# A change to a kernel

A Trainium2 kernel in raw Bass. Each change is traced through the code before it is run; then its result is given, and at the end why.

## The inputs

From the reference program:

~~~python
kernel_name = 'mk_cond_resid_d4_seqx_r4_c012d0'
~~~

The reference program's inputs, by name, type and shape:

~~~text
x: float32 [64, 64, 512]
itok_B_0_15: int32 [64]
itok_B_0_6: int32 [64]
itok_Bx257_0_4111: int32 [64, 257]
itok_B_37_3939: int32 [64]
itok_B_0_7: int32 [64]
fside_8xS_0: float32 [8, 64]
L0_cond_W: float32 [16, 512, 512]
L0_cond_b: float32 [16, 512]
L1_cond_W: float32 [512, 512]
L1_cond_A: float32 [8, 16, 512]
L1_cond_Bm: float32 [8, 512, 16]
L1_cond_scalings: float32 [8]
L2_cond_Wq: float32 [512, 512]
L2_cond_Wk: float32 [256, 512]
L2_cond_Wv: float32 [256, 512]
L2_cond_Wo: float32 [512, 512]
L2_cond_q_norm_scale: float32 [64]
L2_cond_k_norm_scale: float32 [64]
L2_cond_k_blocks: float32 [4112, 4, 16, 64]
L2_cond_v_blocks: float32 [4112, 4, 16, 64]
L3_cond_weights: float32 [8, 64, 64]
~~~

## The kernel

This version passes the check below. Parts that the changes do not touch are left out, as marked.

~~~python
import concourse.bass as bass
from concourse import mybir
from contextlib import ExitStack
F32 = mybir.dt.float32
F32R = mybir.dt.float32r
I32 = mybir.dt.int32
ALU = mybir.AluOpType
ACT = mybir.ActivationFunctionType
AX = mybir.AxisListType
NB, T, D = 64, 64, 512
P = 128
DC = D // P
NP = NB // 2
NE, NA, RANK, NS = 16, 8, 16, 8
H, G, HD = 8, 4, 64
GP = G // 2
BLK, NSLOT, NBLK = 16, 257, 4112
WIN = 256
NK = WIN + T
# ... lines 20 to 24 left out
PREP_STEP = NP - 22
# ... lines 26 to 28 left out
NONE = 60000
BIG = float(2.0 ** 100)
NEGLEN = WIN + WSLOT * BLK
# ... lines 32 to 40 stand in the diff
CS0 = TAB0 + 2 * 2 * 4 * 32
def build(nc, a):
    ctx = ExitStack()
    with ctx:
        def sb(name, shape, dt=F32, scope=ctx):
            return scope.enter_context(nc.sbuf_tensor(name, shape, dt))
        def sem(name):
            return ctx.enter_context(nc.semaphore(name))
        new_rows = nc.dram_tensor("new_rows", (NB * T, KVD), F32).ap()
        x2_dram = nc.dram_tensor("x2_dram", (NP, P, D), F32).ap()
        q_dram = nc.dram_tensor("q_dram", (NB, P, GP * P), F32).ap()
        writer = nc.dram_tensor("writer", (NBLK, BLK), I32).ap()
# ... lines 53 to 66 stand in the diff
        kvl_row = sb("kvl_row", [P, NB], I32)
        ad_row = sb("ad_row", [P, NB], I32)
        fcols = sb("fcols", [P, 12])
# ... lines 70 to 85 left out
        rows = [sb(f"rows{i}", [P, ROWLEN]) for i in range(2)]
# ... lines 87 to 95 left out
        kv = ring[:, :].rearrange("p (s c n) -> p s c n", s=KV_SLOTS, c=3)
# ... lines 97 to 113 left out
        with ExitStack() as first:
            w1_hi, w1_lo = (sb(n, [P, DC, D], F32R, first) for n in ("w1_hi", "w1_lo"))
            wqkv_hi, wqkv_lo = (sb(n, [P, DC, D + KVD], F32R, first) for n in ("wqkv_hi", "wqkv_lo"))
            lora_a = sb("lora_a", [P, DC, P], F32, first)
            lora_b = sb("lora_b", [P, D], F32, first)
            x1t = sb("x1t", [P, DC, P], F32, first)
# ... lines 120 to 135 stand in the diff
        sbias = sb("sbias", [P, 2, 1])
        ps = [ctx.enter_context(nc.psum_tensor(f"ps{i}", [P, 512], F32)) for i in range(8)]
        ps_l0, ps_t2, ps_t3, ps_t1, ps_q, ps_kv, ps_la, ps_l1 = ps
        ps_s, ps_kt, ps_pt, ps_pt2, ps_o, ps_x = ps[0:2], ps[2], ps[3:5], ps[5], ps[6], ps[7]
        ld_ids, ld_small, ld_w1, ld_wqkv, ld_late, ld_wo = (sem(n) for n in (
            "ld_ids", "ld_small", "ld_w1", "ld_wqkv", "ld_late", "ld_wo"))
        cols_i, win_idx_ready, win_loaded = sem("cols_i"), sem("win_idx_ready"), sem("win_loaded")
        dv = sem("dv")
        pool_set, gains_ready = sem("pool_set"), sem("gains_ready")
        runs_stored, runs_loaded, none_stored = sem("runs_stored"), sem("runs_loaded"), sem("none_stored")
        merged_ready, writer_stored, table_loaded = sem("merged_ready"), sem("writer_stored"), sem("table_loaded")
        rows_ready, idx_t, idx_ready = sem("rows_ready"), sem("idx_t"), sem("idx_ready")
        ld_in = [sem(f"ld_in{i}") for i in range(2)]
        ld_w0 = [sem(f"ld_w0{i}") for i in range(4)]
        l0_done, t1_done, la_done, h_done = sem("l0_done"), sem("t1_done"), sem("la_done"), sem("h_done")
        t2_done, qkv_done, t3_done = sem("t2_done"), sem("qkv_done"), sem("t3_done")
        x1_ready, xam_ready, x2_ready = sem("x1_ready"), sem("xam_ready"), sem("x2_ready")
        ss_ready, ab_ready = sem("ss_ready"), sem("ab_ready")
        wo_hi_ready, wo_lo_ready, othi_ready = sem("wo_hi_ready"), sem("wo_lo_ready"), sem("othi_ready")
        w_hi_ready, w1_lo_ready, wqkv_lo_ready = sem("w_hi_ready"), sem("w1_lo_ready"), sem("wqkv_lo_ready")
        x1hi_ready, x1lo_ready, x2hi_ready, x2lo_ready = (sem(n) for n in ("x1hi_ready", "x1lo_ready", "x2hi_ready", "x2lo_ready"))
        x1t_ready, qt_ready, sqv_ready = sem("x1t_ready"), sem("qt_ready"), sem("sqv_ready")
        xb_ready, tab_ready, rms_a, rms_ready = sem("xb_ready"), sem("tab_ready"), sem("rms_a"), sem("rms_ready")
        rot_sum, rot_ready = sem("rot_sum"), sem("rot_ready")
        st_x2 = [sem(f"st_x2{i}") for i in range(2)]
        st_kv = [sem(f"st_kv{i}") for i in range(2)]
        st_q = [sem(f"st_q{i}") for i in range(2)]
        ld_q = [sem(f"ld_q{i}") for i in range(4)]
        ld_pair = [sem(f"ld_pair{i}") for i in range(2)]
        g_old = [sem(f"g_old{i}") for i in range(KV_SLOTS)]
        g_new = [sem(f"g_new{i}") for i in range(KV_SLOTS)]
# ... lines 167 to 173 stand in the diff
        SMALL_DMAS = 10
        IN_DMAS = 6
        PAIR_DMAS = 5
        def loop(eng, step, slots, first, end, last):
            for n in range(first):
                step(n, n // slots, n % slots)
            with eng.Fori(first // slots, last // slots) as j:
                for s in range(slots):
                    step(j * slots + s, j, s)
            for n in range(last, end):
                step(n, n // slots, n % slots)
        def on(n, lag, count):
            return not isinstance(n, int) or 0 <= n - lag < count
        def wait(eng, semaphore, value):
            if not isinstance(value, int) or value > 0:
                eng.wait_ge(semaphore, value)
        waits_passed = {"pool": sem("pool_waits_passed"), "dve": sem("dve_waits_passed")}
# ... lines 191 to 196 left out
        def _(sp):
# ... lines 198 to 232 left out
            def phase_one(k, j, s):
                if on(k, 0, NP):
                    load_in(k, j, s)
                if on(k, 3, NP):
                    t = (s + 1) % 2
                    sp.wait_ge(x2_ready, k - 2)
                    sp.dma_start(x2_dram[bass.ds(k - 3, 1)].rearrange("o p d -> (o p) d"), x2[:, t, :]).then_inc(st_x2[t], 16)
                if on(k, 4, NP):
                    sp.wait_ge(rot_ready, k - 3)
                    sp.wait_ge(sqv_ready, k - 3)
# ... lines 243 to 250 stand in the diff
            sp.dma_start(tok_dram, tok1[0:NB, :]).then_inc(runs_stored, 16)
            sp.dma_start(blk_dram, win_f[0:NB, 1, 0:RUNS]).then_inc(runs_stored, 16)
# ... lines 253 to 255 left out
            sp.dma_start(tok_row.rearrange("p r o -> p (r o)"), tok_dram.rearrange("b n -> (b n)").partition_broadcast(P)).then_inc(
                runs_loaded, 16)
            sp.dma_start(blk_row[:, :], blk_dram.rearrange("b n -> (b n)").partition_broadcast(P)).then_inc(runs_loaded, 16)
            with sp.Fori(2, NP // 2) as j:
                for s in range(2):
                    phase_one(j * 2 + s, j, s)
            sp.wait_ge(merged_ready, 1)
            sp.dma_start(wo_stage, a["wo"]).then_inc(ld_wo, 16)
            for k in range(NP, NP + 4):
                phase_one(k, k // 2, k % 2)
            for s in range(2):
                sp.wait_ge(st_q[s], NP // 2 * 16)
                sp.wait_ge(st_x2[s], NP // 2 * 16)
            sp.wait_ge(pool_set, 3)
            def load_queries(b, s):
                wait(sp, s_done, b * G - 3 * G if not isinstance(b, int) or b >= 4 else 0)
                sp.dma_start(q_in[:, s, :, :].rearrange("p g m -> p (g m)"),
                             q_dram[bass.ds(b, 1)].rearrange("o p n -> (o p) n")).then_inc(ld_q[s], 16)
            for b in range(2):
                load_queries(b, b)
            def phase_two(b, j, s):
                if on(b, -2, NB):
                    load_queries(b + 2, (s + 2) % 4)
                if s % 2 == 0 and on(b, 6, NB):
                    k, t = (b // 2 if isinstance(b, int) else j * 2 + s // 2) - 3, 1 - s // 2
                    sp.wait_ge(x4_ready, k + 1)
                    sp.dma_start(a["out"][bass.ds(k, 1)].rearrange("o p d -> (o p) d"), x4[:, t, :]).then_inc(st_out[t], 16)
                if s % 2 == 0 and on(b, 2, NB):
                    k, t = (b // 2 if isinstance(b, int) else j * 2 + s // 2) - 1, 1 - s // 2
                    wait(sp, x4_ready, k - 1)
                    sp.dma_start(x2_in[:, t, :], x2_dram[bass.ds(k, 1)].rearrange("o p d -> (o p) d")).then_inc(ld_pair[t], 16)
# ... lines 287 to 299 left out
        def _(pool):
# ... lines 301 to 329 left out
            def phase_one(k, j, s):
                if on(k, 2, NP):
                    pool.wait_ge(ss_ready, k - 1)
                    nc.gpsimd.tensor_tensor(rms[:, s, :], ss[:, s, :], neg_half[:, :], ALU.pow).then_inc(rms_ready, 1)
                    pool.wait_ge(ab_ready, k - 1)
                    wait(pool, rot_ready, k - 2)
                    nc.gpsimd.tensor_tensor(rot[:, :, :], rot_a[:, :, :], rot_b[:, :, :], ALU.add).then_inc(rot_sum, 1)
                    pool.wait_ge(rot_sum, k - 1)
                    pool.wait_ge(rms_ready, k - 1)
                    wait(pool, t3_done, k - 3)
                    wait(pool, st_kv[s], 16 * (j - 1))
                    nc.gpsimd.tensor_tensor(q_rot[:, s, :].rearrange("p (g d) -> p g d", d=HD), rot[:, 0:8, :],
                                            rms[:, s, 0:8].unsqueeze(2).to_broadcast([P, 8, HD]), ALU.mult)
                    nc.gpsimd.tensor_tensor(kv_out[:, s, 0:256].rearrange("p (g d) -> p g d", d=HD), rot[:, 8:12, :],
                                            rms[:, s, 8:12].unsqueeze(2).to_broadcast([P, 4, HD]), ALU.mult).then_inc(rot_ready, 1)
                if on(k, -1, NP):
                    sum_x_bias(k + 1, j + s, 1 - s)
                if on(k, 0, NP):
                    wait(pool, ab_ready, k - 1)
                    nc.gpsimd.tensor_tensor(tab[:, s, :, :, :].rearrange("p w f n -> p w (f n)"),
                                            gains[:, :, :, :].rearrange("p w f n -> p w (f n)"),
                                            cs[:, s, :].unsqueeze(1).to_broadcast([P, 2, P]), ALU.mult).then_inc(tab_ready, 1)
                if isinstance(k, int) and k in SIDE:
# ... lines 353 to 366 stand in the diff
                    pool.wait_ge(pv_done, PV_INCS * (b - KV_SLOTS + 1))
# ... lines 368 to 373 stand in the diff
                                        in_offset=bass.IndirectOffsetOnAxis(ap=idx[0:OWN, b, 4:5], axis=0)).then_inc(g_new[s], 16)
                pool.wait_ge(g_old[s], 32 * (b // KV_SLOTS + 1))
                for c in range(2):
# ... lines 377 to 384 stand in the diff
                gather_new(b)
                if b + KV_AHEAD < NB:
                    gather_old(b + KV_AHEAD)
        @block.tensor
        def _(pe):
            def phase_one(k, j, s):
                r = 1 - s
                if on(k, 0, NP):
# ... lines 393 to 396 left out
                    for c in range(DC):
                        for h in range(2):
                            last = nc.tensor.matmul(ps_l0[T * h:T * h + T, :], xt[:, s, c, T * h:T * h + T],
                                                    w0[:, 2 * s + h, c * D:(c + 1) * D], start=(c == 0), stop=(c == DC - 1))
                    last.then_inc(l0_done, 1)
                if on(k, 1, NP):
                    pe.wait_ge(x2_ready, k)
                    wait(pe, x2lo_ready, k - 1)
                    for c in range(DC):
                        last = nc.tensor.transpose(ps_t2[:, c * P:(c + 1) * P], x2[:, r, c * P:(c + 1) * P], ident[:, :])
                    last.then_inc(t2_done, 1)
                if isinstance(k, int) and k == NP:
# ... lines 409 to 416 stand in the diff
                    wait(pe, qt_ready, k - 2)
                    for c in range(DC):
                        last = nc.tensor.transpose(ps_t3[:, c * P:(c + 1) * P], q_rot[:, s, c * P:(c + 1) * P], ident[:, :])
                    last.then_inc(t3_done, 1)
                if on(k, 0, NP):
# ... lines 422 to 425 left out
                    for c in range(DC):
                        last = nc.tensor.transpose(ps_t1[:, c * P:(c + 1) * P], x1[:, s, c * P:(c + 1) * P], ident[:, :])
                    last.then_inc(t1_done, 1)
                if on(k, 1, NP):
# ... lines 430 to 440 left out
                    for ps_out, n0 in ((ps_q, 0), (ps_kv, D)):
                        for c in range(DC):
                            nc.tensor.matmul(ps_out[:, :], x2t_lo[:, c, :], wqkv_hi[:, c, n0:n0 + D], start=False, stop=False)
                        for c in range(DC):
                            last = nc.tensor.matmul(ps_out[:, :], x2t_hi[:, c, :], wqkv_lo[:, c, n0:n0 + D], start=False, stop=(c == DC - 1))
                    last.then_inc(qkv_done, 1)
                if on(k, 0, NP):
                    pe.wait_ge(x1t_ready, k + 1)
                    wait(pe, xam_ready, k)
                    for c in range(DC):
                        last = nc.tensor.matmul(ps_la[:, 0:P], lora_a[:, c, :], x1t[:, c, :], start=(c == 0), stop=(c == DC - 1))
                    last.then_inc(la_done, 1)
# ... lines 453 to 463 left out
                    nc.tensor.matmul(ps_l1[:, :], xam[:, s, :], lora_b[:, :], start=False, stop=True).then_inc(h_done, 1)
            loop(pe, phase_one, 2, 4, NP + 2, NP)
            pe.wait_ge(idx_ready, 1)
            pe.wait_ge(x2_ready, NP)
# ... lines 468 to 482 stand in the diff
            def phase_two(b, j, s):
                r = (s - 1) % KV_SLOTS
# ... lines 485 to 487 left out
                def scores(g):
                    wait(pe, sm_ready, G * b + g - 1)
                    if g % 2 == 0:
# ... lines 491 to 522 stand in the diff
                        for n, (o_part, w_part) in enumerate(((ot_hi, wo_hi), (ot_hi, wo_lo), (ot_lo, wo_hi))):
                            last = nc.tensor.matmul(ps_x[:, :], o_part[:, pair_s, c, :], w_part[:, c, :],
                                                    start=(c == 0 and n == 0), stop=(c == DC - 1 and n == 2))
                    return last
                if on(b, 0, NB):
# ... lines 528 to 541 stand in the diff
                        pe.wait_ge(wo_hi_ready, 1)
                        pe.wait_ge(wo_lo_ready, 1)
                    wait(pe, x4_ready, pair)
                    project(range(DC // 2))
# ... lines 546 to 556 stand in the diff
                    nc.tensor.matmul(ps_x[:, :], bd[:, pair_s, :], x3[:, pair_s, :], start=True, stop=True).then_inc(l3_done, 1)
            loop(pe, phase_two, KV_SLOTS, KV_SLOTS, NB + 3, NB - KV_SLOTS)
        @block.scalar
        def _(act):
            act.wait_ge(ld_w1, 4 * 16)
            nc.scalar.activation(w1_hi[:, :, :], w1_stage, ACT.Copy).then_inc(w_hi_ready, 1)
            def phase_one(k, j, s):
                r = 1 - s
                if on(k, 1, NP):
                    act.wait_ge(t2_done, k)
                    wait(act, qkv_done, k - 1)
                    nc.scalar.activation(x2t_hi[:, :, :].rearrange("p c t -> p (c t)"), ps_t2[:, :], ACT.Copy).then_inc(x2hi_ready, 1)
                if on(k, 2, NP):
                    act.wait_ge(t3_done, k - 1)
                    wait(act, st_q[s], 16 * j - 16)
                    nc.scalar.activation(q_t[:, s, :, :, :], ps_t3[:, :].rearrange("p (c h t) -> p h c t", c=DC, h=2),
                                         ACT.Copy).then_inc(qt_ready, 1)
                if on(k, 0, NP):
                    act.wait_ge(t1_done, k + 1)
                    wait(act, h_done, k)
                    nc.scalar.activation(x1t_hi[:, :, :].rearrange("p c t -> p (c t)"), ps_t1[:, :], ACT.Copy).then_inc(x1hi_ready, 1)
                    nc.scalar.activation(x1t[:, :, :].rearrange("p c t -> p (c t)"), ps_t1[:, :], ACT.Copy).then_inc(x1t_ready, 1)
                if isinstance(k, int) and k == 0:
                    act.wait_ge(ld_wqkv, 3 * 16)
                    nc.scalar.activation(wqkv_hi[:, :, :], wqkv_stage, ACT.Copy).then_inc(w_hi_ready, 1)
                if on(k, 2, NP):
                    act.wait_ge(qt_ready, k - 1)
                    act.dma_start(q_dram[bass.ds(k * 2 - 4, 2)].rearrange("h p n -> p h n"),
                                  q_t[:, s, :, :, :].rearrange("p h c t -> p h (c t)")).then_inc(st_q[s], 16)
                if on(k, 1, NP):
                    act.wait_ge(qkv_done, k)
                    wait(act, ss_ready, k - 1)
                    nc.scalar.activation(sq[:, 0:8, :].rearrange("p g d -> p (g d)"), ps_q[:, :], ACT.Square)
                    nc.scalar.activation(sq[:, 8:12, :].rearrange("p g d -> p (g d)"), ps_kv[:, 0:256], ACT.Square)
                    wait(act, st_kv[r], 16 * (j - 1 + s))
                    nc.scalar.activation(kv_out[:, r, 256:512], ps_kv[:, 256:512], ACT.Copy).then_inc(sqv_ready, 1)
            loop(act, phase_one, 2, 4, NP + 2, NP)
# ... lines 594 to 600 stand in the diff
            nc.scalar.activation(wo_hi[:, :, :], wo_stage, ACT.Copy).then_inc(wo_hi_ready, 1)
            for p in range(GP):
                copy_keys(0, 0, p)
# ... lines 604 to 627 stand in the diff
                    copy_keys(b + 1, s + 1, 1)
# ... lines 629 to 635 stand in the diff
            loop(act, phase_two, 4, 4, NB + 1, NB - 4)
        @block.vector
        def _(dve):
            chain = [0]
            def link(ins):
                chain[0] += 1
# ... lines 642 to 648 stand in the diff
            link(V.tensor_scalar(icol[:, 3:4], icol[:, 2:3], 4, None, ALU.logical_shift_right))
            link(V.tensor_scalar(icol[:, 6:7], icol[:, 0:1], 4, None, ALU.logical_shift_right))
            link(V.tensor_tensor(icol[:, 4:5], icol[:, 3:4], fcols[:, BROW:BROW + 1], ALU.add))
            V.tensor_tensor(icol[:, 5:6], icol[:, 6:7], fcols[:, BROW:BROW + 1], ALU.add).then_inc(win_idx_ready, 1)
            link(V.tensor_scalar(scol[:, 1:2], icol[:, 0:1], float(WIN), None, ALU.is_ge))
            link(V.tensor_tensor(scol[:, 2:3], scol[:, 1:2], icol[:, 1:2], ALU.mult))
            link(V.scalar_tensor_tensor(icol[:, 7:8], icol[:, 0:1], float(WIN), scol[:, 2:3], ALU.min, ALU.add))
            for n in range(BITS):
                link(V.tensor_scalar(icol[:, 8:9], icol[:, 7:8], n, 1, ALU.logical_shift_right, ALU.bitwise_and))
                link(V.tensor_copy(bits[:, n:n + 1], icol[:, 8:9]))
            link(V.tensor_copy(scol[:, 3:4], icol[:, 1:2]))
            link(V.tensor_scalar(tmp1[:, :], mrow[:, :], scol[:, 3:4], None, ALU.subtract))
            link(V.tensor_scalar(tok1[:, :], tmp1[:, :], fcols[:, BCOL:BCOL + 1], None, ALU.add))
# ... lines 662 to 668 stand in the diff
                    link(V.tensor_scalar(gains[:, w, f, :], gain_in[:, w, 32 * half:32 * half + 32], g * sign, None, ALU.mult))
            V.tensor_copy(scol[:, 4:5], scol[:, 3:4]).then_inc(gains_ready, 1)
# ... lines 671 to 708 left out
            def shift_rows(part):
                for i in range(3 * part, 3 * part + 3):
                    n = BITS - 1 - i
                    size = NK + 2 ** n - 1
                    src, dst = rows[i % 2], rows[(i + 1) % 2]
# ... lines 714 to 727 stand in the diff
            for m in range(3):
                for part in range(MERGE_PARTS):
                    SIDE[PREP_STEP + MERGE_PARTS * m + part] = lambda m=m, part=part: merge_runs(m, part)
            def phase_one(k, j, s):
                r = 1 - s
                if on(k, 0, NP):
                    dve.wait_ge(l0_done, k + 1)
                    dve.wait_ge(xb_ready, k + 1)
                    wait(dve, t1_done, k - 1)
                    wait(dve, x2_ready, k - 1)
                    V.tensor_tensor(x1[:, s, :], ps_l0[:, :], xb[:, s, :], ALU.add).then_inc(x1_ready, 1)
                if on(k, 1, NP):
                    dve.wait_ge(x2hi_ready, k)
                    V.tensor_tensor(x2t_lo[:, :, :].rearrange("p c t -> p (c t)"), ps_t2[:, :],
                                    x2t_hi[:, :, :].rearrange("p c t -> p (c t)").bitcast(F32), ALU.subtract).then_inc(x2lo_ready, 1)
                if on(k, 0, NP):
                    dve.wait_ge(x1t_ready, k + 1)
                    V.tensor_tensor(x1t_lo[:, :, :], x1t[:, :, :], x1t_hi[:, :, :].bitcast(F32), ALU.subtract).then_inc(x1lo_ready, 1)
                if isinstance(k, int) and k in SIDE:
                    SIDE[k]()
                if on(k, 0, NP):
                    dve.wait_ge(la_done, k + 1)
                    wait(dve, h_done, k - 1)
                    V.tensor_tensor(xam[:, s, :].rearrange("p (h t) -> p h t", h=2), ps_la[:, 0:P].rearrange("p (h t) -> p h t", h=2),
                                    lora_mask[:, bass.ds(k * 2, 2)].unsqueeze(2).to_broadcast([P, 2, T]), ALU.mult).then_inc(xam_ready, 1)
                if on(k, 1, NP):
                    dve.wait_ge(sqv_ready, k)
                    wait(dve, rms_ready, k - 2)
                    V.tensor_reduce(ss[:, r, :], sq[:, :, :], AX.X, ALU.add).then_inc(rms_a, 1)
                    dve.wait_ge(rms_a, k)
                    V.tensor_scalar(ss[:, r, :], ss[:, r, :], 1.0 / HD, EPS, ALU.mult, ALU.add).then_inc(ss_ready, 1)
                    dve.wait_ge(tab_ready, k)
                    wait(dve, rot_sum, k - 1)
                    for w, src, g0, n in ((0, ps_q, 0, 8), (1, ps_kv, 8, 4)):
                        u = src[:, 0:n * HD].rearrange("p (g d) -> p g d", d=HD)
                        t = tab[:, r, w, :, :]
                        V.tensor_tensor(rot_a[:, g0:g0 + n, :], u, t[:, 0:2, :].rearrange("p f n -> p (f n)").unsqueeze(1).to_broadcast(
                            [P, n, HD]), ALU.mult)
                        V.tensor_tensor(rot_b[:, g0:g0 + n, 0:32], u[:, :, 32:64], t[:, 2, :].unsqueeze(1).to_broadcast([P, n, 32]), ALU.mult)
                        last = V.tensor_tensor(rot_b[:, g0:g0 + n, 32:64], u[:, :, 0:32], t[:, 3, :].unsqueeze(1).to_broadcast([P, n, 32]),
                                               ALU.mult)
                    last.then_inc(ab_ready, 1)
                if on(k, 0, NP):
                    dve.wait_ge(h_done, k + 1)
                    wait(dve, t2_done, k - 1)
                    wait(dve, st_x2[s], 16 * j)
                    V.tensor_tensor(x2[:, s, :], ps_l1[:, :], x1[:, s, :], ALU.add).then_inc(x2_ready, 1)
# ... lines 775 to 791 stand in the diff
                    V.tensor_tensor(ot_lo[:, t, :, T * h:T * h + T], ps_o[:, 0:2 * P].rearrange("p (c t) -> p c t", c=2 * GP),
                                    ot_hi[:, t, :, T * h:T * h + T].bitcast(F32), ALU.subtract).then_inc(ot_ready, 1)
                turn = s % 2 == 0 and on(b, 4, NB)
                pair, pair_s = (b // 2 if isinstance(b, int) else j * 2 + s // 2) - 2, s // 2
# ... lines 796 to 821 stand in the diff
                    dve.wait_ge(ld_pair[pair_s], PAIR_DMAS * 16 * j)
                    V.tensor_tensor(x3[:, pair_s, :], ps_x[:, :], x2_in[:, pair_s, :], ALU.add).then_inc(x3_ready, 1)
# ... lines 824 to 827 left out
                if turn:
# ... lines 829 to 831 left out
                    V.scalar_tensor_tensor(x4[:, pair_s, :], ps_x[:, :], sbias[:, pair_s, 0:1], x3[:, pair_s, :],
                                           ALU.add, ALU.add).then_inc(x4_ready, 1)
            loop(dve, phase_two, 4, 8, NB + 3, NB - 4)
def kernel(x, itok_B_0_15, itok_B_0_6, itok_Bx257_0_4111, itok_B_37_3939, itok_B_0_7, fside_8xS_0, L0_cond_W, L0_cond_b,
# ... lines 836 to 840 left out
    A = np.ascontiguousarray
# ... lines 842 to 850 left out
    arrays = {
# ... lines 852 to 867 left out
        "wv": A(np.asarray(L2_cond_Wv).reshape(G * HD, DC, P).transpose(2, 1, 0)),
        "wo": A(wo.reshape(P, DC, D)),
        "kvrows": A(kvrows),
        "w3": A(np.asarray(L3_cond_weights)),
        "b3": A(np.asarray(fside_8xS_0)[:, :, None]),
# ... lines 873 to 883 stand in the diff
    angle = np.arange(NSLOT * BLK, dtype=np.float32)[:, None] * inv.astype(np.float32)
    cos, sin = np.cos(angle).astype(np.float32), np.sin(angle).astype(np.float32)
    arrays.update({
        "fcols": fcols,
# ... lines 888 to 895 stand in the diff
    aps = {n: nc.dram_tensor("in_" + n, v.shape, mybir.dt.from_np(v.dtype), kind="ExternalInput").ap() for n, v in arrays.items()}
    aps["out"] = nc.dram_tensor("out", (NP, P, D), F32, kind="ExternalOutput").ap()
    build(nc, aps)
    r = run_bass_kernel_spmd(nc, [{"in_" + n: v for n, v in arrays.items()}], core_ids=[0])
    return r.results[0]["out"].reshape(NB, T, D)
~~~

## The check

Each version is built for the chip and then run in the instruction-level simulator with its race detector on. The run must end, and the outputs must be finite and agree with the reference within bounds. A version can fail by a data race, a semaphore race, a deadlock, NaN or inf, wrong values, a read of memory that it has not written, or a refusal by the build. The simulator fills memory that was never written with NaN and refuses most reads of bytes that still belong to an earlier tile.

## Change 1, to the kernel above

~~~diff
--- before.py
+++ after.py
@@ -32,9 +32,10 @@
 BITS = 9
 ROWLEN = NK + 2 ** BITS
 KV_SLOTS = 8
-KV_AHEAD = 2
-PV_INCS = 2
-OWN = T
+KV_AHEAD = 4
+KV_EARLY = 2
+PV_INCS = 1
+OWN = P
 XT0 = 4 * DC * D
 ROT0 = XT0 + 2 * DC * P
 TAB0 = ROT0 + 3 * 12 * HD
@@ -53,14 +54,13 @@
         tok_dram = nc.dram_tensor("tok_dram", (NB, RUNS * BLK), F32).ap()
         blk_dram = nc.dram_tensor("blk_dram", (NB, RUNS), F32).ap()
         ident = sb("ident", [P, P])
-        band = sb("band", [P, NK])
-        neg_iota = sb("neg_iota", [P, NK])
+        iota = sb("iota", [P, WIN])
         gains = sb("gains", [P, 2, 4, 32])
         gain_in = sb("gain_in", [P, 2, HD])
         ids_sb = sb("ids_sb", [1, 3, NB], I32)
         lora_mask = sb("lora_mask", [P, NB])
         neg_half = sb("neg_half", [P, 12])
-        thr = sb("thr", [P, NB])
+        first_key = sb("first_key", [P, NB])
         idx = sb("idx", [P, NB, 5], I32)
         scol = sb("scol", [P, 24])
         icol = sb("icol", [P, 16], I32)
@@ -120,16 +120,16 @@
             x1t_hi, x1t_lo, x2t_hi, x2t_lo = (sb(n, [P, DC, P], F32R, first) for n in ("x1t_hi", "x1t_lo", "x2t_hi", "x2t_lo"))
         q_in = sb("q_in", [P, 4, GP, P])
         wo_hi, wo_lo = (sb(n, [P, DC, D], F32R) for n in ("wo_hi", "wo_lo"))
-        kt = sb("kt", [P, 2, GP, NK])
+        kt = sb("kt", [P, 2, GP, T + NK])
         big = sb("big", [P, 2 * 2 * G * NK])
         sm = big[:, 0:2 * G * NK].rearrange("p (s g n) -> p s g n", s=2, g=G)
-        prob = big[:, 2 * G * NK:].rearrange("p (s g n) -> p s g n", s=2, g=G)
-        mask = sb("mask", [P, 2, NK])
+        prob = big[:, 2 * G * NK:].rearrange("p (s n) -> p s n", s=2)
+        mask = sb("mask", [P, 2, T + NK])
         neg_max = sb("neg_max", [P, 2, G])
         row_sum = sb("row_sum", [P, 2, G])
         recip = sb("recip", [P, 2, G])
         pt = sb("pt", [P, 2, 2, 2, P])
-        pt2 = sb("pt2", [T, 2, 2, P])
+        pt2 = sb("pt2", [P, 2, P])
         ot_hi, ot_lo = (sb(n, [P, 2, DC, P], F32R) for n in ("ot_hi", "ot_lo"))
         x2_in, x3, x4 = x_in, bias_in, x1
         bd = sb("bd", [P, 2, P])
@@ -167,7 +167,7 @@
         s_done, kt_done, pt_done, pv_done = sem("s_done"), sem("kt_done"), sem("pt_done"), sem("pv_done")
         wo_done, l3_done = sem("wo_done"), sem("l3_done")
         mask_ready, sm_ready, recip_ready = sem("mask_ready"), sem("sm_ready"), sem("recip_ready")
-        pt_ready, pt2_ready, ot_ready = sem("pt_ready"), sem("pt2_ready"), sem("ot_ready")
+        pt0_ready, pt1_ready, pt2_ready, ot_ready = sem("pt0_ready"), sem("pt1_ready"), sem("pt2_ready"), sem("ot_ready")
         x3_ready, x4_ready = sem("x3_ready"), sem("x4_ready")
         e_ready, kt_ready, prob_ready = sem("e_ready"), sem("kt_ready"), sem("prob_ready")
         st_out = [sem(f"st_out{i}") for i in range(2)]
@@ -243,8 +243,10 @@
                     sp.dma_start(new_rows[bass.ds((k - 4) * P, P), :], kv_out[:, s, :]).then_inc(st_kv[s], 16)
             for k in range(2, 4):
                 phase_one(k, k // 2, k % 2)
-            sp.dma_start(band[:, :], a["band"]).then_inc(ld_late, 16)
-            sp.dma_start(neg_iota[:, :], a["negiota"]).then_inc(ld_late, 16)
+            sp.dma_start(iota[:, :], a["iota"].partition_broadcast(P)).then_inc(ld_late, 16)
+            for s in range(2):
+                sp.dma_start(mask[:, s, 0:T], a["own"]).then_inc(ld_late, 16)
+                sp.dma_start(mask[:, s, NK:], a["own"]).then_inc(ld_late, 16)
             sp.wait_ge(pool_set, 1)
             sp.dma_start(writer.rearrange("n o -> (n o)").rearrange("(p m) -> p m", p=P), none_i[:, :]).then_inc(none_stored, 16)
             sp.wait_ge(cols_i, 1)
@@ -353,14 +355,6 @@
                     SIDE[k]()
             sum_x_bias(0, 0, 0)
             pool.wait_ge(gains_ready, 1)
-            loop(pool, phase_one, 2, 4, NP + 2, PREP_STEP)
-            pool.wait_ge(idx_ready, 1)
-            pool.wait_ge(l0_done, NP)
-            pool.wait_ge(h_done, NP)
-            pool.wait_ge(qkv_done, NP)
-            nc.gpsimd.memset(bd[:, :, :], 0.0).then_inc(pool_set, 1)
-            pool.wait_ge(rot_ready, NP)
-            pool.wait_ge(tab_ready, NP)
             def gather_old(b):
                 s = b % KV_SLOTS
                 if b >= KV_SLOTS:
@@ -368,6 +362,19 @@
                 for c in range(2):
                     pool.indirect_dma_start(out=kv[:, s, c, :], out_offset=None, in_=a["kvrows"],
                                             in_offset=bass.IndirectOffsetOnAxis(ap=idx[:, b, c:c + 1], axis=0)).then_inc(g_old[s], 16)
+            loop(pool, phase_one, 2, 4, NP + 1, PREP_STEP)
+            pool.wait_ge(idx_ready, 1)
+            pool.wait_ge(l0_done, NP)
+            for b in range(KV_EARLY):
+                gather_old(b)
+            phase_one(NP + 1, (NP + 1) // 2, (NP + 1) % 2)
+            for b in range(KV_EARLY, KV_AHEAD):
+                gather_old(b)
+            pool.wait_ge(h_done, NP)
+            pool.wait_ge(qkv_done, NP)
+            nc.gpsimd.memset(bd[:, :, :], 0.0).then_inc(pool_set, 1)
+            pool.wait_ge(rot_ready, NP)
+            pool.wait_ge(tab_ready, NP)
             def gather_new(b):
                 s = b % KV_SLOTS
                 pool.indirect_dma_start(out=kv[0:OWN, s, 2, :], out_offset=None, in_=new_rows,
@@ -377,8 +384,6 @@
                     pool.indirect_dma_start(out=kv[:, s, c, :], out_offset=None, in_=new_rows,
                                             in_offset=bass.IndirectOffsetOnAxis(ap=idx[:, b, 2 + c:3 + c], axis=0),
                                             bounds_check=NB * T - 1, oob_is_err=False).then_inc(g_new[s], 16)
-            for b in range(KV_AHEAD):
-                gather_old(b)
             for s in range(2):
                 pool.wait_ge(st_kv[s], NP // 2 * 16)
             for b in range(NB):
@@ -409,8 +414,7 @@
                     pe.wait_ge(rows_ready, 1)
                     pe.wait_ge(x1hi_ready, NP)
                     for c in range(3):
-                        n = P if c < 2 else T
-                        last = nc.tensor.transpose(ps_t1[0:n, c * P:(c + 1) * P], rows[1][:, c * P:c * P + n], ident[:, :])
+                        last = nc.tensor.transpose(ps_t1[:, c * P:(c + 1) * P], rows[1][:, c * P:(c + 1) * P], ident[:, :])
                     last.then_inc(idx_t, 1)
                 if on(k, 2, NP):
                     pe.wait_ge(rot_ready, k - 1)
@@ -468,15 +472,15 @@
             pe.wait_ge(ab_ready, NP)
             pe.wait_ge(sqv_ready, NP)
             pe.wait_ge(qt_ready, NP)
-            pe.wait_ge(ld_late, 2 * 16)
+            own_kt = ps_kt[:, 0:T + NK].rearrange("p (n t) -> p n t", t=T)[:, 0::5, :]
             def transpose_keys(b, j, s, p):
                 if p == 0:
                     pe.wait_ge(g_old[s], 32 * (j + 1))
                     pe.wait_ge(g_new[s], 48 * (j + 1))
                 wait(pe, kt_ready, 2 * b + p)
-                for c in range(3):
-                    n = P if c < 2 else T
-                    last = nc.tensor.transpose(ps_kt[:, c * P:c * P + n], kv[0:n, s, c, p * P:(p + 1) * P], ident[0:n, 0:n])
+                for c in range(2):
+                    nc.tensor.transpose(ps_kt[:, T + c * P:T + (c + 1) * P], kv[:, s, c, p * P:(p + 1) * P], ident[:, :])
+                last = nc.tensor.transpose(own_kt, kv[:, s, 2, p * P:(p + 1) * P], ident[:, :])
                 last.then_inc(kt_done, 1)
             for p in range(GP):
                 transpose_keys(0, 0, 0, p)
@@ -491,32 +495,38 @@
                         pe.wait_ge(kt_ready, 2 * b + g // 2 + 1)
                     if g == 0:
                         pe.wait_ge(ld_q[s % 4], 16 * (j * 2 + s // 4 + 1))
-                    r0 = HD * (g % 2)
-                    nc.tensor.matmul(ps_s[g % 2][:, 0:NK], q_in[r0:r0 + HD, s % 4, g // 2, :], kt[r0:r0 + HD, s % 2, g // 2, :],
+                    r0, k0 = HD * (g % 2), T * (1 - g % 2)
+                    nc.tensor.matmul(ps_s[g % 2][:, 0:NK], q_in[r0:r0 + HD, s % 4, g // 2, :], kt[r0:r0 + HD, s % 2, g // 2, k0:k0 + NK],
                                      start=True, stop=True).then_inc(s_done, 1)
-                def transpose_probs(p):
-                    pe.wait_ge(prob_ready, G * b - G + 2 * p + 2)
-                    wait(pe, pt_ready, 2 * b - 3 + p)
-                    wait(pe, pt2_ready, 2 * b - 2 + p)
-                    for q in range(2):
-                        for c in range(3):
-                            n = P if c < 2 else T
-                            dst = ps_pt[p][:, (q * 2 + c) * P:(q * 2 + c + 1) * P] if c < 2 else \
-                                ps_pt2[0:T, (p * 2 + q) * P:(p * 2 + q + 1) * P]
-                            last = nc.tensor.transpose(dst, prob[:, r % 2, 2 * p + q, c * P:c * P + n], ident[:, :])
+                def transpose_probs():
+                    for p, copied in ((0, pt0_ready), (1, pt1_ready)):
+                        pe.wait_ge(prob_ready, G * b - G + 2 * p + 2)
+                        wait(pe, copied, b - 1)
+                        for q in range(2):
+                            for c in range(2):
+                                last = nc.tensor.transpose(ps_pt[p][:, (q * 2 + c) * P:(q * 2 + c + 1) * P],
+                                                           prob[:, r % 2, (5 * p + 3 * q + c) * P:(5 * p + 3 * q + c + 1) * P], ident[:, :])
+                        last.then_inc(pt_done, 1)
+                    wait(pe, pt2_ready, b - 1)
+                    for p in range(GP):
+                        last = nc.tensor.transpose(ps_pt2[:, p * P:(p + 1) * P], prob[:, r % 2, (5 * p + 2) * P:(5 * p + 3) * P], ident[:, :])
                     last.then_inc(pt_done, 1)
-                def values(p):
-                    pe.wait_ge(pt_ready, 2 * b - 1 + p)
-                    pe.wait_ge(pt2_ready, 2 * b - 1 + p)
-                    if p == 0:
-                        wait(pe, ot_ready, b - 1)
-                    for c in range(3):
-                        n = P if c < 2 else T
+                def values():
+                    pe.wait_ge(pt0_ready, b)
+                    pe.wait_ge(pt1_ready, b)
+                    wait(pe, ot_ready, b - 1)
+                    for p in range(GP):
+                        for c in range(2):
+                            for q in range(2):
+                                v0 = G * HD + (2 * p + q) * HD
+                                nc.tensor.matmul(ps_o[HD * q:HD * q + HD, p * P:(p + 1) * P], kv[:, r, c, v0:v0 + HD], pt[:, p, q, c, :],
+                                                 start=(c == 0 and p == 0), stop=False, skip_group_check=True)
+                    pe.wait_ge(pt2_ready, b)
+                    for p in range(GP):
                         for q in range(2):
-                            rhs = pt[:, p, q, c, :] if c < 2 else pt2[:, p, q, :]
                             v0 = G * HD + (2 * p + q) * HD
-                            last = nc.tensor.matmul(ps_o[HD * q:HD * q + HD, p * P:(p + 1) * P], kv[0:n, r, c, v0:v0 + HD], rhs,
-                                                    start=(c == 0), stop=(c == 2))
+                            last = nc.tensor.matmul(ps_o[HD * q:HD * q + HD, p * P:(p + 1) * P], kv[T * q:T * q + T, r, 2, v0:v0 + HD],
+                                                    pt2[T * q:T * q + T, p, :], start=False, stop=(p == GP - 1), skip_group_check=True)
                     last.then_inc(pv_done, 1)
                 def project(chunks):
                     for c in chunks:
@@ -528,14 +538,12 @@
                     scores(0)
                     scores(1)
                 if on(b, 1, NB):
-                    transpose_probs(0)
+                    transpose_probs()
                 if on(b, 0, NB):
                     scores(2)
                     scores(3)
                 if on(b, -1, NB):
                     transpose_keys(b + 1, j + (s == KV_SLOTS - 1), (s + 1) % KV_SLOTS, 0)
-                if on(b, 1, NB):
-                    transpose_probs(1)
                 if first_half:
                     pe.wait_ge(ot_ready, 2 * pair + 2)
                     if isinstance(b, int) and b == 3:
@@ -546,11 +554,9 @@
                 if second_half:
                     project(range(DC // 2, DC)).then_inc(wo_done, 1)
                 if on(b, 1, NB):
-                    values(0)
+                    values()
                 if on(b, -1, NB):
                     transpose_keys(b + 1, j + (s == KV_SLOTS - 1), (s + 1) % KV_SLOTS, 1)
-                if on(b, 1, NB):
-                    values(1)
                 if second_half:
                     pe.wait_ge(x3_ready, pair + 1)
                     pe.wait_ge(ld_pair[pair_s], PAIR_DMAS * 16 * (j * 2 + s // 4))
@@ -594,7 +600,7 @@
             def copy_keys(b, s, p):
                 act.wait_ge(kt_done, 2 * b + p + 1)
                 wait(act, s_done, G * b - G if not isinstance(b, int) or b >= 2 else 0)
-                nc.scalar.activation(kt[:, s % 2, p, :], ps_kt[:, 0:NK], ACT.Copy).then_inc(kt_ready, 1)
+                nc.scalar.activation(kt[:, s % 2, p, :], ps_kt[:, 0:T + NK], ACT.Copy).then_inc(kt_ready, 1)
             act.wait_ge(ld_wo, 16)
             act.wait_ge(h_done, NP)
             act.wait_ge(qkv_done, NP)
@@ -604,24 +610,24 @@
             def phase_two(b, j, s):
                 def exps(g):
                     act.wait_ge(sm_ready, G * b + g + 1)
-                    wait(act, pt_done, 2 * b - 2)
-                    nc.scalar.activation(prob[:, s % 2, g, :], sm[:, s % 2, g, :], ACT.Exp, bias=neg_max[:, s % 2, g:g + 1],
+                    wait(act, pt_done, 3 * b - 3)
+                    nc.scalar.activation(prob[:, s % 2, g * NK:(g + 1) * NK], sm[:, s % 2, g, :], ACT.Exp, bias=neg_max[:, s % 2, g:g + 1],
                                          scale=-1.0, accum_out=row_sum[:, s % 2, g:g + 1]).then_inc(e_ready, 1)
-                def copy_own(p):
-                    act.wait_ge(pt_done, 2 * b - 1 + p)
-                    wait(act, pv_done, 2 * b - 3 + p)
-                    nc.scalar.activation(pt2[:, p, :, :].rearrange("p q t -> p (q t)"),
-                                         ps_pt2[0:T, p * 2 * P:(p + 1) * 2 * P], ACT.Copy).then_inc(pt2_ready, 1)
+                def copy_second():
+                    act.wait_ge(pt_done, 3 * b - 1)
+                    wait(act, pv_done, b - 1)
+                    nc.scalar.activation(pt[:, 1, :, :, :].rearrange("p q c t -> p (q c t)"), ps_pt[1][:, :], ACT.Copy).then_inc(pt1_ready, 1)
+                def copy_own():
+                    act.wait_ge(pt_done, 3 * b)
+                    nc.scalar.activation(pt2[:, :, :].rearrange("p q t -> p (q t)"), ps_pt2[:, 0:GP * P], ACT.Copy).then_inc(pt2_ready, 1)
                 if on(b, 0, NB):
                     exps(0)
                     exps(1)
                 if on(b, 1, NB):
-                    copy_own(0)
+                    copy_second()
+                    copy_own()
                 if on(b, 0, NB):
                     exps(2)
-                if on(b, 1, NB):
-                    copy_own(1)
-                if on(b, 0, NB):
                     exps(3)
                 if on(b, -1, NB):
                     copy_keys(b + 1, s + 1, 0)
@@ -629,7 +635,7 @@
                 if on(b, 1, NB):
                     pair = (b - 1) // 2 if isinstance(b, int) else j * 2 + (s - 1) // 2
                     h = (s - 1) % 2
-                    act.wait_ge(pv_done, 2 * b)
+                    act.wait_ge(pv_done, b)
                     wait(act, wo_done, pair - 1)
                     nc.scalar.activation(ot_hi[:, ((s - 1) % 4) // 2, :, T * h:T * h + T],
                                          ps_o[:, 0:2 * P].rearrange("p (c t) -> p c t", c=2 * GP), ACT.Copy).then_inc(othi_ready, 1)
@@ -642,7 +648,7 @@
                 ins.then_inc(dv, 1)
                 dve.wait_ge(dv, chain[0])
             V = nc.vector
-            BCOL, ACOL, BROW, R0 = 0, 1, 2, 3
+            BCOL, ACOL, BROW, R0, TCOL = 0, 1, 2, 3, 6
             dve.wait_ge(ld_small, SMALL_DMAS * 16)
             link(V.tensor_scalar(icol[:, 1:2], icol[:, 0:1], BLK - 1, None, ALU.bitwise_and))
             link(V.tensor_scalar(icol[:, 2:3], icol[:, 0:1], float(WIN), 0.0, ALU.subtract, ALU.max))
@@ -662,7 +668,8 @@
             link(V.scalar_tensor_tensor(tok1[:, :], tmp1[:, :], 0.0, tok1[:, :], ALU.is_ge, ALU.mult))
             link(V.scalar_tensor_tensor(tok1[:, :], tmp1[:, :], float(T - 1), tok1[:, :], ALU.is_le, ALU.mult))
             link(V.tensor_scalar(lora_mask[:, :], ad_row[:, :], fcols[:, ACOL:ACOL + 1], scol[:, 0:1], ALU.is_equal, ALU.mult))
-            link(V.tensor_scalar(thr[:, :], kvl_row[:, :], -BIG, BIG * WIN, ALU.mult, ALU.add))
+            link(V.tensor_scalar(first_key[:, :], kvl_row[:, :], -1.0, float(WIN), ALU.mult, ALU.add))
+            link(V.tensor_scalar(first_key[:, :], first_key[:, :], fcols[:, TCOL:TCOL + 1], None, ALU.max))
             link(V.tensor_scalar(gain_in[:, :, :], gain_in[:, :, :], 1.0, None, ALU.add))
             for w, g in ((0, -1.0 / 16.0), (1, 1.0)):
                 for f, half, sign in ((0, 0, 1.0), (1, 1, 1.0), (2, 1, -1.0), (3, 0, 1.0)):
@@ -714,14 +721,14 @@
                     link(V.tensor_tensor(shifted[:, 0:size], src[:, 2 ** n:2 ** n + size], src[:, 0:size], ALU.subtract))
                     link(V.scalar_tensor_tensor(dst[:, 0:size], shifted[:, 0:size], bits[:, n:n + 1], src[:, 0:size], ALU.mult, ALU.add))
                 if part == 2:
+                    link(V.tensor_copy(rows[1][:, NK:NK + T], rows[1][:, WIN:NK]))
                     V.tensor_copy(scol[:, 7:8], scol[:, 3:4]).then_inc(rows_ready, 1)
             def take_indices():
                 dve.wait_ge(idx_t, 1)
                 tview = ps_t1[:, :].rearrange("p (c w b) -> p c w b", c=4, w=2)
                 for c, w, col in ((0, 0, 0), (1, 0, 1), (0, 1, 2), (1, 1, 3)):
                     V.tensor_copy(idx[:, :, col], tview[:, c, w, :])
-                V.memset(idx[T:P, :, 4], 0)
-                V.tensor_copy(idx[0:T, :, 4], tview[0:T, 2, 1, :]).then_inc(idx_ready, 1)
+                V.tensor_copy(idx[:, :, 4], tview[:, 2, 1, :]).then_inc(idx_ready, 1)
             SIDE = {2: take_tables, ROW_STEP: make_rows, NP: take_indices}
             for part in range(3):
                 SIDE[ROW_STEP + 1 + part] = lambda part=part: shift_rows(part)
@@ -775,17 +782,17 @@
             loop(dve, phase_one, 2, 4, NP + 2, PREP_STEP)
             def make_mask(b, s):
                 wait(dve, sm_ready, G * b - G)
-                V.scalar_tensor_tensor(mask[:, s % 2, :], neg_iota[:, :], thr[:, bass.ds(b, 1)], band[:, :],
-                                       ALU.add, ALU.max).then_inc(mask_ready, 1)
-            dve.wait_ge(ld_late, 2 * 16)
+                V.tensor_scalar(mask[:, s % 2, T:NK], iota[:, :], first_key[:, bass.ds(b, 1)], BIG,
+                                ALU.is_lt, ALU.mult).then_inc(mask_ready, 1)
+            dve.wait_ge(ld_late, 5 * 16)
             make_mask(0, 0)
             dve.wait_ge(wo_hi_ready, 1)
             V.tensor_tensor(wo_lo[:, :, :], wo_stage, wo_hi[:, :, :].bitcast(F32), ALU.subtract).then_inc(wo_lo_ready, 1)
             def phase_two(b, j, s):
-                def copy_probs(p):
-                    dve.wait_ge(pt_done, 2 * b - 1 + p)
-                    wait(dve, pv_done, 2 * b - 3 + p)
-                    V.tensor_copy(pt[:, p, :, :, :].rearrange("p q c t -> p (q c t)"), ps_pt[p][:, :]).then_inc(pt_ready, 1)
+                def copy_first():
+                    dve.wait_ge(pt_done, 3 * b - 2)
+                    wait(dve, pv_done, b - 1)
+                    V.tensor_copy(pt[:, 0, :, :, :].rearrange("p q c t -> p (q c t)"), ps_pt[0][:, :]).then_inc(pt0_ready, 1)
                 def split_outputs():
                     dve.wait_ge(othi_ready, b)
                     h, t = (s - 1) % 2, ((s - 1) % 4) // 2
@@ -796,26 +803,25 @@
                 def masked(g):
                     dve.wait_ge(s_done, G * b + g + 1)
                     wait_alone(dve, "dve", e_ready, G * b + g - 2 * G + 1)
-                    V.tensor_tensor_reduce(sm[:, s % 2, g, :], ps_s[g % 2][:, 0:NK], mask[:, s % 2, :], 1.0, 3.0e38,
+                    k0 = T * (1 - g % 2)
+                    V.tensor_tensor_reduce(sm[:, s % 2, g, :], ps_s[g % 2][:, 0:NK], mask[:, s % 2, k0:k0 + NK], 1.0, 3.0e38,
                                            ALU.add, ALU.min, accum_out=neg_max[:, s % 2, g:g + 1]).then_inc(sm_ready, 1)
                 if on(b, 0, NB):
                     dve.wait_ge(mask_ready, b + 1)
                     masked(0)
                     masked(1)
                 if on(b, 1, NB):
-                    copy_probs(0)
+                    copy_first()
                 if on(b, 0, NB):
                     masked(2)
                     masked(3)
-                if on(b, 1, NB):
-                    copy_probs(1)
                 if on(b, 0, NB):
                     dve.wait_ge(e_ready, G * b + G)
                     wait(dve, prob_ready, G * b - G)
                     V.reciprocal(recip[:, s % 2, :], row_sum[:, s % 2, :]).then_inc(recip_ready, 1)
                     dve.wait_ge(recip_ready, b + 1)
                     for g in range(G):
-                        V.tensor_scalar(prob[:, s % 2, g, :], prob[:, s % 2, g, :], recip[:, s % 2, g:g + 1], None,
+                        V.tensor_scalar(prob[:, s % 2, g * NK:(g + 1) * NK], prob[:, s % 2, g * NK:(g + 1) * NK], recip[:, s % 2, g:g + 1], None,
                                         ALU.mult).then_inc(prob_ready, 1)
                 if turn:
                     dve.wait_ge(wo_done, pair + 1)
@@ -873,11 +879,12 @@
     }
     row = np.arange(P)
     b, half = row % NB, row // NB
-    i, t = np.arange(NK)[None, :], (row % T)[:, None]
+    i, t = np.arange(T)[None, :], (row % T)[:, None]
     fcols = np.zeros((P, 12), np.float32)
     fcols[:, 0] = T * b + 1
     fcols[:, 1] = row // RANK
     fcols[:, 2] = b * NWIN
+    fcols[:, 6] = row % T + 1
     for m in range(3):
         fcols[:, 3 + m] = RUNS * b + 2 * m + half
     inv = np.float32(1.0) / np.float32(10000.0) ** (np.arange(HD // 2, dtype=np.float32) / np.float32(HD // 2))
@@ -888,8 +895,8 @@
         "mrow": A(np.broadcast_to(np.arange(RUNS * BLK, dtype=np.float32), (P, RUNS * BLK))),
         "runrow": A(np.broadcast_to(np.arange(NRUN, dtype=np.float32), (P, NRUN))),
         "ident": np.eye(P, dtype=np.float32),
-        "band": np.where((i > t) & (i <= WIN + t), 0.0, BIG).astype(np.float32),
-        "negiota": A(np.broadcast_to(-BIG * i, (P, NK)).astype(np.float32)),
+        "own": np.where(i <= t, 0.0, BIG).astype(np.float32),
+        "iota": np.arange(WIN, dtype=np.float32),
         "rope": A(np.concatenate([cos, cos, sin, sin], axis=1)),
     })
     nc = bacc.Bacc("TRN2", target_bir_lowering=False, num_devices=1)
~~~

### Trace

1. The hunks in order.
- Constants: `KV_AHEAD` 2→4, new `KV_EARLY = 2`, `PV_INCS` 2→1, `OWN` 64→128.
- Tiles: `band`, `neg_iota` become `iota` [P, 256]; `thr` becomes `first_key`. `kt` and `mask` grow to T+NK = 384 columns; `prob` is flat per slot; `pt2` is [P, 2, P].
- Semaphores: `pt_ready` splits into `pt0_ready` and `pt1_ready`.
- SP: five `ld_late` DMAs, four of them into `mask`.
- Pool: `gather_old` moves early; the loop ends at NP+1, then `phase_one(NP + 1)`.
- PE: index transposes are full width; own keys go to two places of `ps_kt`; `transpose_probs` and `values` are merged; the `ld_late` wait goes.
- ACT: `copy_keys` takes 384 columns; `copy_second` and `copy_own` replace the old copies.
- DVE: `first_key`, duplicated index columns, `make_mask` on the middle 256 columns, `copy_first`, shifted mask views.
- Host: `own`, `iota`, `fcols[:, 6]`.

2. Index duplication. The last shift is i=8, n=0: `dst` is `rows[1]`, size 320. `rows[1][:, 320:384]` is then copied from 256:320, within ROWLEN = 832 and without overlap. `link` waits before `rows_ready`. The transpose for c=2 reads 256:384, so `tview[:, 2, 1, :]` gives partitions 64..127 the same own rows. `idx[:, :, 4]` is fully written, and `OWN = P` fits it.

3. Key layout. `own_kt` selects n=0 and n=5 of six 64-column groups: columns 0..63 and 320..383. Window keys fill 64..319. Even g has k0=64 (window, own); odd g has k0=0 (own, window). The mask views use the same k0. 384 fp32 is 1536 bytes, inside one bank. Closed.

4. Probability layout. Two heads cover 640 columns, five chunks. Head 0 window is chunks 0,1; chunk 2 holds head 0 own (256..319) and head 1 own (320..383); head 1 window is chunks 3,4. The formula 5p+3q+c gives 0,1 and 3,4 for p=0, and 5,6 and 8,9 for p=1. Own chunks are 2 and 7. In `values`, `pt2[T*q:...]` pairs with `kv[T*q:...]`, both at the same start partition 0 or 64.

5. Accumulation in `ps_o`. Can `start` on q=1 destroy q=0's sums? The Trainium skill's PSUM page says a starting matmul clears bits over the whole bank, but only on the quadrants it writes. q=0 writes partitions 0..63 and q=1 64..127, so each start stays in its own half. For p=1 there is no start: columns 128..255 were cleared by p=0's start, so c=0 overwrites and later matmuls add. Row tiles 0 and 64 write different quadrants. Closed.

6. Counts. `pt_done` rises by three per block: phase b reaches 3b-2, 3b-1, 3b, the values in `copy_first`, `copy_second`, `copy_own`. At b=1 these are 1, 2, 3; at b=64 they are 190, 191, 192. `exps` waits 3b-3, when block b-2's `prob` has been transposed. `copy_own` has no `pv_done` wait, but `copy_second` just before it on ACT waits `pv_done` b-1. `ps_pt` rewrites wait b-1 copies. `pv_done` is one per block and `PV_INCS = 1`; `othi` waits b.

7. Order for a cycle. PE in phase b: scores 0,1; transposes of b-1; scores 2,3; keys; `values`. `values` needs `copy_second` and `copy_own`, which ACT issues before exps 2 and 3 and which need only `pt_done`. `copy_keys(b+1, ., 1)` needs PE past `values`, which needs no later ACT work. No cycle.

8. Pool gathers. Slots 0..3 are 1536 elements each, 0..6143, below XT0 = 8192, so in the `w0` part of the ring, free after `l0_done` NP. `idx_ready` comes from DVE step NP, which needs Pool only through step NP. Pool then runs NP+1. Slots 4..7 follow `rot_ready` and `tab_ready` NP. Main-loop `gather_old(b+4)` waits for `pv_done` b-3, reached in PE phase b-3, which needs gathers up to b-2, already issued. Closed.

9. Mask arithmetic. `first_key` = max(256-kvl, t+1) and masks i < first_key, equal to the old `i > t` and kvl limits. `own` allows i ≤ t, the old i ≤ WIN+t. `ld_late` gets 1+4 = 5 DMAs, matching `5 * 16`.

10. Where does `mask` live, and when may it first be written? It is opened after `with ExitStack() as first:` closes, as are `q_in`, `wo_hi`, `kt`, `big`. The `sbuf_tensor` context frees on exit, so these reuse the addresses of `w1_*`, `wqkv_*`, `lora_*`, `x1t*`. Bytes from the base of `first`: `w1_hi`, `w1_lo` 0..16384; `wqkv_hi` ..32768; `wqkv_lo` ..49152 (KVD = 512); `lora_a` ..51200; the rest ..63488. After closing: `q_in` ..4096, `wo_hi`/`wo_lo` ..20480, `kt` (6144) ..26624, `big` (20480) ..47104, `mask` (3072) 47104..50176. So `mask` lies on the end of `wqkv_lo` and the start of `lora_a`.

11. The other users agree with this overlay: Pool waits `h_done` and `qkv_done` NP before `memset(bd...)`, ACT waits both before writing `wo_hi`, and SP waits `pool_set` 3 before loading `q_in`. The old mask was first written by DVE's `make_mask`, after phase one.

12. The new writer is `sp.dma_start(mask[:, s, 0:T], a["own"])`, issued straight after `for k in range(2, 4): phase_one(...)`. The printed waits there reach `x2_ready` k-2 = 1 at k=3; no `qkv_done` or `la_done` wait at NP = 32 stands before it. PE still executes `matmul(ps_la[:, 0:P], lora_a[:, c, :], ...)` and `matmul(ps_out[:, :], x2t_hi..., wqkv_lo...)` for about thirty more pairs. Those reads are ordered against the DMA by nothing. `iota`, like `band` before it, is opened ahead of `first` and is safe; `mask` is not.

13. The consequence: the DMA runs beside PE reads of the same bytes, an unordered write and read. The values would also be wrong, since 2^100 or 0 replaces weight data in `wqkv_lo` and `lora_a`. With the race detector on, the unordered access is met during phase one, before any output comparison.

14. Ranking. Layout, counts, accumulation flags and gathers close. The early `mask` DMA into memory still owned by `wqkv_lo` and `lora_a` holds on every schedule. The forecast is a data race; corrupted values or a read of another tile's bytes would be later or alternative signs of the same fault.

Verdict before the run: it fails with a data race (chance of passing: 5 in 100).

### Result

The version failed with a data race.

~~~text
RaceCondition: Single-core race (core 0)
WRITE(mask) without proper synchronization with prior op READ(wqkv_lo) which is PE instruction #69, but this WRITE is only synchronized with PE instructions through #37. The current op is SDMA packets on HWDGE queue of SP (qSPDynamicHW) engines 0,1,2,3,4,5,6,7,8,9,10,11,12,13,14,15 (#52 on engine 0).
Prior Instruction I-2819 :  PE Matmult out=[dt.float32@ps5_set:[[512, 128], [1, 512]]] in=[dt.float32r@wqkv_lo_set+3584:[[4096, 128], [1, 512]], dt.float32r@x2t_hi_set+384:[[512, 128], [1, 128]]] start_tensor_calc=False stop_tensor_calc=True tile_size=(128, 128) tile_position=(0, 0)  update:S[qkv_done]++1
Current Instruction I-352 :  SP DMACopy out=[dt.float32@mask_set:[[768, 128], [1, 64]]] in=[dt.float32@in_own_set:[[64, 128], [1, 64]]] queue=qSPDynamicHW mode=Copy oob_is_err=True cce_op=AluOpType.bypass single_packet=False ant_dge_precooked=True  update:S[ld_late]+=16
~~~

## Trying a fix

Step 12 found this fault. The WRITE is the SP copy of `a["own"]` into `mask`, inc `ld_late`; the READ is PE #69, c=3 of `wqkv_lo` into `ps_kv`, inc `qkv_done`. The copy is ordered only through PE #37; the four copies belong after `pool_set` 3.

~~~diff
--- before.py
+++ after.py
@@ -245,7 +245,4 @@
                 phase_one(k, k // 2, k % 2)
             sp.dma_start(iota[:, :], a["iota"].partition_broadcast(P)).then_inc(ld_late, 16)
-            for s in range(2):
-                sp.dma_start(mask[:, s, 0:T], a["own"]).then_inc(ld_late, 16)
-                sp.dma_start(mask[:, s, NK:], a["own"]).then_inc(ld_late, 16)
             sp.wait_ge(pool_set, 1)
             sp.dma_start(writer.rearrange("n o -> (n o)").rearrange("(p m) -> p m", p=P), none_i[:, :]).then_inc(none_stored, 16)
@@ -270,4 +267,7 @@
                 sp.wait_ge(st_x2[s], NP // 2 * 16)
             sp.wait_ge(pool_set, 3)
+            for s in range(2):
+                sp.dma_start(mask[:, s, 0:T], a["own"]).then_inc(ld_late, 16)
+                sp.dma_start(mask[:, s, NK:], a["own"]).then_inc(ld_late, 16)
             def load_queries(b, s):
                 wait(sp, s_done, b * G - 3 * G if not isinstance(b, int) or b >= 4 else 0)
~~~

Pool raises `pool_set` to 3 after waiting for `h_done` and `qkv_done` at NP, so every PE read of `wqkv_lo` and `lora_a` precedes the copies. `ld_late` still totals 80. DVE waits longer before `make_mask(0, 0)`, but the third `pool_set` needs DVE only through `phase_one`, so no cycle forms. The main risk is a second fault in phase two, which the first run never reached: the merged `values`, the own key view, or left-out lines. Chance of passing: 85 in 100.

The patched version passed the check.

The pass confirms that the patch cures the fault and that the late copies form no cycle; the patched version was not run on a chip. It gives up the overlap of the `own` copies with phase one. The copies could also stand behind direct SP waits for `h_done` and `qkv_done` at NP. The change's other hunks passed only together, so none is proven alone.

## Why change 1 failed

The rule comes from the code, where `mask` reuses the bytes of a closed scope, and from the message: a DMA may not overwrite such bytes until their last reader is ordered before it. Before the change only DVE wrote `mask`, after its phase one, which waits `h_done` and `sqv_ready` to 32. A chip would be harmed: 0 or 2^100 lands in weights that later pairs multiply.

The trace in hindsight. The forecast was right. Steps 10 and 12 decided it: step 10 placed `mask` at bytes 47104..50176, and step 12 found no wait for the last readers ahead of the DMA. Step 7's "need only `pt_done`" leaves out `copy_second`'s wait for `pv_done` at b-1, which step 6 names and which makes no cycle. The message bears out step 10's inferred address reuse. Step 12 did not have the `load_in` lines; the message's limit of PE #37 closes that doubt. Step 8 took the ring's `w0` part partly from left-out lines; the patched version's pass fits it, as it fits the layout and counts of steps 2 to 9. The trace named no separate second fault, and the patched version showed none.

To carry over. When a change adds or moves a write into a tile, find the closed scope whose bytes the tile reuses. Check that the write is ordered, by a direct wait or through a chain of waits, after every earlier read and write of those bytes. A semaphore on the DMA's completion orders only what comes after it.
